# A change to a kernel

A Trainium2 kernel in raw Bass. Each change is traced through the code before it is run; then its result is given, and at the end why.

## The inputs

The reference program's inputs, by name, type and shape:

~~~text
L0_attn_x: float32 [2, 1024, 256]
L0_attn_Wq: float32 [256, 256]
L0_attn_Wk: float32 [256, 256]
L0_attn_Wv: float32 [256, 256]
L0_attn_Wo: float32 [256, 256]
L0_ffn_w_gate_up: float32 [2048, 256]
L0_ffn_w_down: float32 [256, 1024]
L1_attn_Wq: float32 [2048, 256]
L1_attn_Wk: float32 [512, 256]
L1_attn_Wv: float32 [512, 256]
L1_attn_Wo: float32 [256, 2048]
L1_attn_Wkc: float32 [32, 128]
L1_attn_Wgslc: float32 [16, 256]
L1_attn_Wgswa: float32 [16, 256]
L1_ffn_w_gate: float32 [1024, 256]
L1_ffn_w_up: float32 [1024, 256]
L1_ffn_w_down: float32 [256, 1024]
L2_attn_W_in: float32 [256, 4640]
L2_attn_b_in: float32 [4640]
L2_attn_conv_w: float32 [2560, 4]
L2_attn_conv_b: float32 [2560]
L2_attn_A_log: float32 [32]
L2_attn_D_param: float32 [32]
L2_attn_dt_bias: float32 [32]
L2_attn_norm_w: float32 [2048]
L2_attn_W_out: float32 [2048, 256]
L2_attn_b_out: float32 [256]
L2_attn_mup_vector: float32 [4640]
L2_ffn_w1: float32 [704, 256]
L2_ffn_w2: float32 [704, 256]
L2_ffn_w3: float32 [256, 704]
L3_attn_Ws: float32 [256, 32]
L3_attn_Wa: float32 [256, 32]
L3_attn_Wo: float32 [256, 256]
L3_attn_bo: float32 [256]
L3_ffn_router_w: float32 [256, 16]
L3_ffn_W1: float32 [16, 256, 512]
L3_ffn_W2: float32 [16, 512, 256]
~~~

## The kernel

This version passes the check below. Parts that the changes do not touch are left out, as marked.

~~~python
import numpy as np
from contextlib import ExitStack
import concourse.bass as bass
# ... lines 4 to 9 stand in the diff
T = 2048
NT = 16
# ... lines 12 to 17 stand in the diff
    def wait(self, tokens):
        for sem, value in tokens:
            if value > self.seen.get(id(sem), 0):
                self.seen[id(sem)] = value
                self.queue.append(lambda e, s=sem, v=value: e.wait_ge(s, v))
    def __call__(self, f, *tokens, mark=True):
        self.wait(flat(tokens))
        if not mark:
            self.queue.append(f)
            return None
        self.count += 1
        self.queue.append(lambda e, s=self.sem: f(e).then_inc(s, 1))
        return (self.sem, self.count)
    def last(self):
        return (self.sem, self.count)
def flat(tokens):
    for t in tokens:
        if t is None:
            continue
        if isinstance(t, list):
            yield from flat(t)
        else:
            yield t
class Ring:
    def __init__(self, bufs):
        self.bufs, self.free, self.at = bufs, [[] for _ in bufs], -1
    def take(self):
        self.at = (self.at + 1) % len(self.bufs)
        return self.at, self.bufs[self.at], self.free[self.at]
    def done(self, i, *tokens):
        self.free[i] = list(flat(tokens))
class Banks:
    def __init__(self, view, n):
        self.view, self.n, self.free, self.at = view, n, [[] for _ in range(n)], 0
    def take(self, two=True):
        w = 2 if two else 1
        self.at += self.at % w
        i = self.at % self.n
        self.at = i + w
        at = slice(i, i + w)
        return at, self.view[:, i * 512:(i + w) * 512], [self.free[j] for j in range(i, i + w)]
    def done(self, at, *tokens):
        for j in range(at.start, at.stop):
            self.free[j] = list(flat(tokens))
class K:
    def __init__(self, nc, ctx, ins, outs):
        self.nc, self.ins, self.outs = nc, ins, outs
        self.A = ctx.enter_context(nc.sbuf_tensor("arena", [128, END], F32))
        self.PS = ctx.enter_context(nc.psum_tensor("ps", [128, 8, 512], F32))
        mk = lambda n: ctx.enter_context(nc.semaphore(n))
        self.pe = Lane("pe", mk("s_pe"))
        self.act = Lane("act", mk("s_act"))
        self.dve = Lane("dve", mk("s_dve"))
        self.pool = Lane("pool", mk("s_pool"))
        self.sp = Lane("sp", mk("s_sp"))
# ... lines 73 to 78 stand in the diff
        v = self.A[:, at:at + n]
        if len(shape) == 2:
            v = v.rearrange("p (a b) -> p a b", a=shape[0])
        elif len(shape) == 3:
            v = v.rearrange("p (a b c) -> p a b c", a=shape[0], b=shape[1])
        return v
    def dma(self, name, out, in_, *tokens, lane=None):
        if name not in self.dsem:
            self.dsem[name] = [self.mk("d_" + name), 0]
        s = self.dsem[name]
        s[1] += 16
        (lane or self.sp)(lambda e, sem=s[0]: e.dma_start(out, in_).then_inc(sem, 16), *tokens, mark=False)
        return (s[0], s[1])
    def barrier(self):
        lanes = [self.pe, self.act, self.dve, self.pool]
        marks = [l.last() for l in lanes]
        for l in lanes + [self.sp]:
            l.wait(marks)
    def consts(self):
        pool, dve = self.pool, self.dve
        self.ident = self.sb(CONST0, 128)
        self.mask = self.sb(CONST0 + 128, 128)
        self.ones = self.sb(CONST0 + 256, 128)
        self.eps = self.sb(CONST0 + 384, 1)
        self.eps8 = self.sb(CONST0 + 385, 1)
        self.zero1 = self.sb(CONST0 + 386, 1)
        self.misc = CONST0 + 400
        t0 = pool(lambda e: e.memset(self.ident, 0.0))
        t1 = pool(lambda e: e.memset(self.mask, 0.0))
        pool(lambda e: e.memset(self.ones, 1.0))
        pool(lambda e: e.memset(self.eps, 1e-5))
        pool(lambda e: e.memset(self.zero1, 0.0))
        pool(lambda e: e.affine_select(out=self.ident, in_=self.ident, compare_op=ALU.not_equal, fill=1.0,
                                       base=0, pattern=[[-1, 128]], channel_multiplier=1), t0)
        t = pool(lambda e: e.affine_select(out=self.mask, in_=self.mask, compare_op=ALU.is_ge, fill=NEG,
# ... lines 114 to 125 stand in the diff
            t = dve(lambda e, i=i: e.bn_aggr(mv[:, i, :], st[:, i, :]), t)
        t = act(lambda e: e.activation(sd, mv[:, :, 1], ACT.Sqrt, bias=self.eps), t)
        trs = dve(lambda e: e.reciprocal(sd, sd), t)
        tl = []
        tm = self.dve.last()
        for i0 in range(0, NT, 4):
            pend = []
            (b0, p0, f0), (b1, p1, f1) = ps.take(), ps.take()
            for i in range(i0, i0 + 4):
                if XN is None:
                    k, xn, fr = tmp.take()
                else:
                    xn, fr = XN[:, i, :], []
                t = dve(lambda e, i=i, xn=xn: e.tensor_scalar(xn, X[:, i, :], mv[:, i, 0:1], sd[:, i:i + 1],
                                                              ALU.subtract, ALU.mult), trs, tm, fr)
                for c, (p, f) in enumerate(((p0, f0), (p1, f1))):
                    t2 = pe(lambda e, p=p, xn=xn, c=c, j=i - i0: e.transpose(
                        p[:, j * 128:j * 128 + 128], xn[:, c * 128:c * 128 + 128], self.ident), t, f)
                if XN is None:
                    tmp.done(k, t2)
            a = act(lambda e, p=p0, i0=i0: e.activation(XNT[:, 0, i0 * 128:i0 * 128 + 512], p, ACT.Copy), t2)
            b = dve(lambda e, p=p1, i0=i0: e.tensor_copy(XNT[:, 1, i0 * 128:i0 * 128 + 512], p), t2)
            ps.done(b0, a)
            ps.done(b1, b)
            tl += [a, b]
        return tl
    def flush(self):
        for f in self.later:
            f()
        self.later = []
    def proj(self, ps, lhsT, rhs, n, nk, *tokens):
        for k in range(nk):
            t = self.pe(lambda e, k=k, a=lhsT(k), b=rhs(k): e.matmul(ps, a, b, start=(k == 0), stop=(k == nk - 1)),
                        *tokens, mark=(k == nk - 1))
        return t
    def project_add(self, X, first, n, ring, lhsT, rhs, nk, *tokens):
        for i in range(0, n, 2):
            pi, p, pf = ring.take()
            for j in range(2):
                t = self.proj(p[:, j * 256:j * 256 + 256], lambda k: lhsT(i + j, k), rhs, 256, nk, pf, *tokens)
            x = X[:, first + i:first + i + 2, :]
            t2 = self.dve(lambda e, p=p, x=x: e.tensor_tensor(x, x, p.rearrange("p (a b) -> p a b", a=2), ALU.add), t)
            ring.done(pi, t2)
        return t
    def ffn(self, X, XNT, nf, wg, wu, wd, rows, gate, work, tw, out_scale=None):
        pe, act, dve = self.pe, self.act, self.dve
        g_r = Ring([self.PS[:, i, :] for i in (0, 1)])
        u_r = Ring([self.PS[:, i, :] for i in (2, 3)])
        d_r = Ring([self.PS[:, i, :] for i in (4, 5, 6, 7)])
        tmp = Ring([self.sb(work + 512 * i, 512) for i in range(3)])
        H = Ring([self.sb(work + 1536 + 512 * nf * i, nf, 512) for i in range(2)])
        def up(tt):
            hi, h, hf = H.take()
            done = []
            tok = slice(tt * 512, tt * 512 + 512)
            for f in range(nf):
                r = rows(f)
                gi, g, gf = g_r.take()
                ui, u, uf = u_r.take()
                tg = self.proj(g[:r, :], lambda k: wg(k, f), lambda k: XNT[:, k, tok], 512, 2, gf, tw)
                tu = self.proj(u[:r, :], lambda k: wu(k, f), lambda k: XNT[:, k, tok], 512, 2, uf, tw)
                ti, s, sf = tmp.take()
                ta = act(lambda e, s=s, g=g, r=r: e.activation(s[:r, :], g[:r, :], gate), tg, sf)
                g_r.done(gi, ta)
                td = dve(lambda e, s=s, u=u, r=r, f=f: e.tensor_tensor(h[:r, f, :], s[:r, :], u[:r, :], ALU.mult),
                         ta, tu, hf)
                u_r.done(ui, td)
                tmp.done(ti, td)
            return tt, hi, h, td
        def down(tt, hi, h, th):
            t = self.project_add(X, tt * 4, 4, d_r, lambda i, k: h[:rows(k), k, i * 128:i * 128 + 128],
                                 lambda k: wd(k)[:rows(k), :], nf, th, tw)
            H.done(hi, t)
        prev = None
        for tt in range(4):
            cur = up(tt)
            if prev:
                down(*prev)
            prev = cur
        down(*prev)
    def attend(self, units, nh, work, score, scale, pscale, pv, rings, npt=4, after=None):
        pe, act, dve, pool = self.pe, self.act, self.dve, self.pool
        s_r, t_r = rings
# ... lines 209 to 213 left out
        def scores(n, u, h):
            qt = u[-1]
# ... lines 216 to 218 left out
            for c in range(0, nk, 512):
                w = min(512, nk - c)
                t = pe(lambda e, c=c, w=w: e.matmul(s[:, c:c + w], q, k(c, c + w), start=True, stop=True), sf, tk,
                       mark=(c + 512 >= nk))
# ... lines 223 to 225 left out
            st = self.sb(small + (n % 2) * 32, 4, 8)
# ... lines 227 to 246 left out
        def blocks(n, u, tp):
            qt = u[-1]
            P = PB[n % 2]
            pts = {}
            def tr(j):
                ti, tp_, tf = t_r.take()
# ... lines 253 to 255 left out
                pi, PT, pf = PTr.take()
# ... lines 257 to 266 left out
            def mul(j):
                pi, PT, t2 = pts[j]
# ... lines 269 to 277 left out
        for n, u in enumerate(units):
            tp = []
# ... lines 280 to 300 left out
    def layer0(self, X, XNT):
        pe, act, dve, pool = self.pe, self.act, self.dve, self.pool
        I = self.ins
        Wq, Wa, Wb = (self.sb(WA0 + 1024 * i, 2, 512) for i in range(3))
        Wv = self.sb(WA0 + 3072, 2, 256)
        Wo = self.sb(WA0 + 4096, 4, 256)
        Tq, Tc, Ts = (self.sb(WA0 + 5120 + 1024 * i, 1024) for i in range(3))
        tmp = Ring([self.sb(WA0 + 8192 + 512 * i, 512) for i in range(2)])
        Wgu = self.sb(WF0, 2, 2048)
        Wd = self.sb(WF0 + 4096, 8, 256)
        tw = [self.dma("w_a", Wq, I["l0_wq"]), self.dma("w_a", Wa, I["l0_wa"]), self.dma("w_a", Wb, I["l0_wb"]),
# ... lines 312 to 315 left out
        self.barrier()
# ... lines 317 to 320 left out
        work = WK0 + 13312
        s_r = Banks(self.PS[:, 0:4, :].rearrange("p a b -> p (a b)"), 4)
        t_r = Ring([self.PS[:, i, :] for i in (4, 5, 6)])
        o_r = Ring([self.PS[:, 7, :]])
# ... lines 325 to 327 left out
        def make_qk(b, ht):
            free = state.get("qfree")
            done = []
            for tt in range(2):
                tok = slice(b * 1024 + tt * 512, b * 1024 + tt * 512 + 512)
                o = slice(tt * 512, tt * 512 + 512)
                W = slice(ht * 128, ht * 128 + 128)
                si, s, sf = s_r.take()
                ta = self.proj(s[:, 0:512], lambda k: Wa[:, k, W], lambda k: XNT[:, k, tok], 512, 2, sf, tw)
                tb = self.proj(s[:, 512:1024], lambda k: Wb[:, k, W], lambda k: XNT[:, k, tok], 512, 2, sf, tw)
                ti, tm, tf_ = tmp.take()
                t1 = dve(lambda e, s=s, o=o: e.tensor_tensor(Kt[:, o], s[:, 0:512], Tc[:, o], ALU.mult), ta, free)
                t2 = dve(lambda e, s=s, o=o, tm=tm: e.tensor_tensor(tm, s[:, 512:1024], Ts[:, o], ALU.mult), tb, tf_)
# ... lines 341 to 352 left out
        def make_v(b):
            for i in range(8):
                oi, o, of = t_r.take()
                tok = slice(b * 1024 + i * 128, b * 1024 + i * 128 + 128)
# ... lines 357 to 361 left out
        cur = {}
        def score(u, h):
            b, ht, qt = u
# ... lines 365 to 370 left out
        def pv(u, j, PT, t2):
            b, ht, qt = u
            if j == 0:
                cur["o"] = o_r.take()
            oi, o, of = cur["o"]
# ... lines 376 to 395 left out
        units = [(b, ht, qt) for b in range(2) for ht in range(4) for qt in range(8)]
        self.attend(units, 4, work, score, 1.0, lambda u, h: None, pv, (s_r, t_r), 3, after_score)
        self.barrier()
# ... lines 399 to 401 left out
        self.barrier()
    def layer1(self, X, XNT):
        pe, act, dve, pool = self.pe, self.act, self.dve, self.pool
        I = self.ins
        Wq = self.sb(WA0, 2, 2048)
        Wk, Wv = self.sb(WA0 + 4096, 2, 512), self.sb(WA0 + 5120, 2, 512)
        Wo = self.sb(WA0 + 6144, 16, 256)
        Tc, Ts = self.sb(WA0 + 10240, 1024), self.sb(WA0 + 11264, 1024)
        Wg = self.sb(WA0 + 12288, 2, 32)
        tmp = Ring([self.sb(EX0 + 512 * i, 512) for i in range(2)])
        Wgu = self.sb(WF0, 2, 2048)
        Wd = self.sb(WF0 + 4096, 8, 256)
        for dst, src in ((Wq, "l1_wq"), (Wk, "l1_wk"), (Wv, "l1_wv"), (Wo, "l1_wo"), (Tc, "l1_tc"), (Ts, "l1_ts"),
                         (Wg, "l1_wg")):
            tw = self.dma("w_a", dst, I[src])
# ... lines 417 to 419 left out
        self.barrier()
# ... lines 421 to 424 left out
        G = self.sb(WK0 + 13312, 16, 16)
        work = WK0 + 13568
        s_r = Banks(self.PS[:, 0:4, :].rearrange("p a b -> p (a b)"), 4)
        t_r = Ring([self.PS[:, i, :] for i in (4, 5, 6)])
        o_r = Ring([self.PS[:, 7, :]])
        state, cur = {}, {}
# ... lines 431 to 436 left out
        tg = dve(lambda e: e.tensor_tensor(G, sg[:, :, 0:16], sg[:, :, 16:32], ALU.add), t)
        state["sg"] = tg
        act.wait([tg])
        scale = float(np.float32(1.0) / np.sqrt(np.float32(128.0)))
        def rotate(W, dst, b, tt, *free):
# ... lines 442 to 448 left out
            t2 = dve(lambda e: e.tensor_tensor(tm[64:128, :], s[0:64, 0:512], Ts[0:64, o], ALU.mult), t, tf_)
# ... lines 450 to 506 left out
        units = [(b, g, qt) for b in range(2) for g in range(4) for qt in range(8)]
        self.attend(units, 4, work, score, 1.0,
                    lambda u, h: G[:, u[0] * 8 + u[2], u[1] * 4 + h:u[1] * 4 + h + 1], pv, (s_r, t_r), 3, after_score)
        self.barrier()
# ... lines 511 to 513 left out
        self.barrier()
    def layer2(self, X, XNT):
        pe, act, dve, pool = self.pe, self.act, self.dve, self.pool
        I = self.ins
# ... lines 518 to 531 left out
        for dst, src in ((Win, "l2_win"), (Wout, "l2_wout"), (vec, "l2_vec"), (dv, "l2_dt"), (bout, "l2_bout")):
# ... lines 533 to 539 left out
        self.barrier()
# ... lines 541 to 550 left out
        Y = self.sb(WK0 + 16400, 2, 1024)
# ... lines 552 to 565 left out
        W = [self.sb(WK0 + 512 * i, 16, 32) for i in range(6)]
# ... lines 567 to 574 left out
        te = act(lambda e: e.activation(W[2], W[1], ACT.Exp), t)
# ... lines 576 to 585 left out
        t2 = dve(lambda e: e.tensor_scalar(W[0], W[0], 0.0, None, ALU.max), tv)
# ... lines 587 to 607 left out
        self.barrier()
        def raw(col, tile, slot, b, *free):
            for tt in range(2):
                tok = slice(b * 1024 + tt * 512, b * 1024 + tt * 512 + 512)
# ... lines 612 to 646 left out
        def conv_x(b, g):
            XC = XCs[g % 2]
# ... lines 649 to 658 left out
        def prep(b, g, c4):
# ... lines 660 to 664 left out
            def load():
                q = slice(32 * gg, 32 * gg + 32)
                for r in range(4):
                    S_["crep"] = self.dma("crep%d" % c4, Crep[32 * r:32 * r + 32, w5], BC[q, ct, w5], S_["bc"],
                                          last.get(("crep", c4)))
                if c4 == 0:
                    gi, sg, gf = sel.take()
                    S_["sg"] = (gi, sg, pool(lambda e: e.tensor_copy(sg.rearrange("p (a b) -> p a b", a=4),
                        self.ident[:, 32 + 4 * g:36 + 4 * g].unsqueeze(2).broadcast_to([128, 4, 32])), gf))
# ... lines 674 to 682 left out
            def cp():
                gi, sg, tsg = S_["sg"]
# ... lines 685 to 709 left out
        def main(b, g, c4):
            XC = XCs[g % 2]
            bt, ct = g // 4, 2 + g // 4
            q = slice(32 * (g % 4), 32 * (g % 4) + 32)
            L = {}
# ... lines 715 to 718 left out
            def one(c):
                o = slice(c * 128, c * 128 + 128)
                di, bd, df = Bd.take()
# ... lines 722 to 727 left out
                tm = dve(lambda e: e.tensor_tensor(LT[:, :, c, :], LT[:, :, c, :],
# ... lines 729 to 731 left out
                if c < 7:
                    si, sp_, sf = sR.take()
                    for h in range(4):
                        tS = pe(lambda e, h=h: e.matmul(sp_[32 * h:32 * h + 32, :], bd[:, h, :],
                                XD[:, c, h * 64:h * 64 + 64], start=True, stop=True), tbd, S_["txd", c], sf,
                                mark=(h == 3))
# ... lines 738 to 741 left out
            def two(c):
# ... lines 743 to 757 left out
                if c < 7:
                    si, sp_, tS = L["s", c]
                    hi, hn, hf = Hb.take()
                    for h in range(4):
                        qq, cc = slice(32 * h, 32 * h + 32), slice(64 * h, 64 * h + 64)
                        if c == 0:
                            th = dve(lambda e, qq=qq, cc=cc: e.tensor_copy(hn[qq, cc], sp_[qq, :]), tS, hf)
                        else:
                            th = dve(lambda e, qq=qq, cc=cc: e.scalar_tensor_tensor(hn[qq, cc], hcur[0][qq, cc],
# ... lines 767 to 770 left out
            def gate(s):
                tile = 2 * g + s
                tok = slice(b * 1024 + c4 * 512, b * 1024 + c4 * 512 + 512)
# ... lines 774 to 781 left out
            def end(s):
# ... lines 783 to 785 left out
                yi, y, _ = L["y"][s]
                t1 = dve(lambda e: e.scalar_tensor_tensor(Y[:, s, w5], XC[:, s, w5], Dv[:, tile:tile + 1], y, ALU.mult,
                                                          ALU.add), L["t"], last.get(("y", c4)))
                yR.done(yi, t1)
                t2 = dve(lambda e: e.tensor_tensor(Y[:, s, w5], Y[:, s, w5], z, ALU.mult), t1, tz)
# ... lines 791 to 799 left out
        def final(b, g, c4):
            w5 = slice(c4 * 512, c4 * 512 + 512)
            L = {}
# ... lines 803 to 805 left out
            def var():
                ai, p, af = aR.take()
                for i in range(4):
                    for s in range(2):
                        qi, sq, tq = L["q", s]
                        t = pe(lambda e, i=i, s=s, sq=sq: e.matmul(p[:, 2 * i:2 * i + 2],
                               sq[:, i * 128:i * 128 + 128], self.ones[:, 0:2], start=(s == 0), stop=(s == 1)), tq, af)
# ... lines 813 to 815 left out
                t = dve(lambda e: e.tensor_scalar(r, p[:, 0:8], 1.0 / 256.0, 1e-5, ALU.mult, ALU.add), t, rf)
# ... lines 817 to 819 left out
            def out(i):
                ri, r, tr = L["r"]
                ai, p, af = aR.take()
                ty = [S_["fin", c4, 0], S_["fin", c4, 1]]
                for j in range(2):
                    c = c4 * 512 + (i + j) * 128
                    t = self.proj(p[:, j * 256:j * 256 + 256], lambda k: Y[:, k, c:c + 128],
                                  lambda k: Wout[:, 2 * g + k, :], 256, 2, af, ty)
                for j in range(2):
                    x = X[:, b * 8 + c4 * 4 + i + j, :]
                    t2 = dve(lambda e, x=x, j=j: e.scalar_tensor_tensor(x, p[:, j * 256:j * 256 + 256],
                             r[:, 2 * (i + j):2 * (i + j) + 1], x, ALU.mult, ALU.add), t, tr)
# ... lines 832 to 837 left out
        for n, (b, g, c4) in enumerate(halves):
            if (g, c4) == (0, 0):
                last["bc"] = [last.get(k) for k in (("main", 1), ("crep", 0), ("crep", 1))]
                conv_bc(b)
                if b == 0:
                    merge(conv_x(b, g))
                merge(prep(b, g, 0))
            nxt = halves[n + 1] if n + 1 < len(halves) else None
            lists = [main(b, g, c4)]
            if nxt and nxt != (1, 0, 0):
                lists.append(prep(*nxt))
            if c4 == 0 and n + 2 < len(halves):
                lists.append(conv_x(*halves[n + 2][:2]))
            if n:
                lists.append(final(*halves[n - 1]))
            merge(*lists)
        merge(final(*halves[-1]))
        self.barrier()
        st = self.sb(WK0, 8)
        tmp = self.sb(WK0 + 512, 1408)
        ps = Ring([self.PS[:, i, :] for i in (0, 1)])
        tf = self.dma("w_f", W3, I["l2_w3"])
        dve.wait([tf])
        for n, w in enumerate((W12[:, :, 0:704], W12[:, :, 704:1408], W3)):
            cols = 768 if n == 2 else 704
            axis = AX.XY
            t = dve(lambda e, n=n, w=w: e.tensor_reduce(st[:, n:n + 1], w, AX.XY, ALU.add, apply_absolute_value=True))
            pi, p, pf = ps.take()
            t = pe(lambda e, n=n, p=p: e.matmul(p[:, 0:1], self.ones, st[:, n:n + 1], start=True, stop=True), t, pf)
            t = dve(lambda e, p=p: e.tensor_scalar(st[:, 3:4], p[:, 0:1], 1.0 / 180224.0, 1e-8, ALU.mult, ALU.add), t)
            ps.done(pi, t)
            t1 = dve(lambda e: e.tensor_scalar(st[:, 4:5], st[:, 3:4], 0.5, None, ALU.mult), t)
            t2 = dve(lambda e: e.tensor_scalar(st[:, 5:6], st[:, 3:4], -0.5, None, ALU.mult), t)
            a, k = (6, 256) if n == 2 else (2, 704)
            tm = tmp[:, 0:1408] if n < 2 else self.sb(WK0 + 512, 1536)
            tm = tm.rearrange("p (a b) -> p a b", a=a)
            t = dve(lambda e, w=w, tm=tm: e.tensor_scalar(tm, w, st[:, 5:6], None, ALU.is_lt), t1, t2)
            t = dve(lambda e, w=w, tm=tm: e.scalar_tensor_tensor(w, w, st[:, 4:5], tm, ALU.is_gt, ALU.subtract), t)
        self.barrier()
        r = lambda f: 64 if f == 5 else 128
        self.ffn(X, XNT, 6, lambda k, f: W12[:, k, f * 128:f * 128 + r(f)],
                 lambda k, f: W12[:, k, 704 + f * 128:704 + f * 128 + r(f)], lambda k: W3[:, k, :],
                 r, ACT.Sigmoid, WK0, tf)
        self.barrier()
# ... lines 882 to 962 stand in the diff
                cur["o"] = o_r.take()
            oi, o, of = cur["o"]
            t = pe(lambda e: e.matmul(o[:, 0:256], PT, XN[:, b * 8 + j, :], start=(j == 0), stop=(j == qt)), t2, of)
            if j == qt:
                st = self.sb(self.misc + (qt % 2) * 32, 4, 8)
                ni, n, nf = nb.take()
                tr = dve(lambda e: e.reciprocal(st[:, 2, 0:1], st[:, 1, 0:1]), t)
                ta = dve(lambda e: e.tensor_scalar(n[:, 0:256], o[:, 0:256], st[:, 2, 0:1], None, ALU.mult), tr, nf)
                o_r.done(oi, ta)
                oi, o, of = o_r.take()
                for c in range(2):
                    tb = pe(lambda e, c=c, o=o: e.transpose(o[:, c * 128:c * 128 + 128], n[:, c * 128:c * 128 + 128],
                                                            self.ident), ta, of)
                tc = act(lambda e, o=o: e.activation(n[:, 256:512], o[:, 0:256], ACT.Copy), tb)
                o_r.done(oi, tc)
                oi, o, of = o_r.take()
                td = self.proj(o[:, 0:256], lambda k: n[:, 256 + k * 128:384 + k * 128], lambda k: Wo[:, k, :], 256, 2,
                               of, tc)
                nb.done(ni, td)
# ... lines 982 to 1034 stand in the diff
        block = ctx.enter_context(nc.Block())
        X = k.sb(X0, 16, 256)
        XNT = k.sb(XNT0, 2, 2048)
        tx = k.dma("x", X, ins["x"])
# ... lines 1039 to 1044 stand in the diff
        k.sp.wait([to])
        @block.sync
        def _(e):
            for f in k.sp.queue:
                f(e)
        @block.tensor
        def _(e):
            for f in k.pe.queue:
                f(e)
        @block.scalar
        def _(e):
            for f in k.act.queue:
                f(e)
        @block.vector
        def _(e):
            for f in k.dve.queue:
                f(e)
        @block.gpsimd
        def _(e):
            for f in k.pool.queue:
                f(e)
def kmajor(w):
    k, n = w.shape
    return np.ascontiguousarray(w.reshape(k // 128, 128, n).transpose(1, 0, 2))
def rope(n, d):
    inv = (np.float32(1.0) / np.power(np.float32(10000.0), np.arange(d // 2, dtype=np.float32) / np.float32(d // 2)))
    ang = np.arange(n, dtype=np.float32)[:, None] * inv.astype(np.float32)[None, :]
    return np.cos(ang).T.astype(np.float32), np.sin(ang).T.astype(np.float32)
def layout(i):
    a = {}
    a["x"] = np.ascontiguousarray(i["L0_attn_x"].reshape(16, 128, 256).transpose(1, 0, 2))
    h = np.arange(16)[:, None] * 16
    lo, hi = np.arange(8), np.arange(8, 16)
    iq = (h + np.concatenate([lo, hi, hi, lo])[None]).ravel()
    ia = (h + np.concatenate([lo, hi, lo, hi])[None]).ravel()
    ib = (h + np.concatenate([hi, lo, hi, lo])[None]).ravel()
    a["l0_wq"] = kmajor(i["L0_attn_Wq"].T[:, iq])
    a["l0_wa"] = kmajor(i["L0_attn_Wk"].T[:, ia])
    a["l0_wb"] = kmajor(i["L0_attn_Wk"].T[:, ib])
    a["l0_wv"] = kmajor(i["L0_attn_Wv"].T)
    wo = np.zeros((16, 32, 256), np.float32)
    wo[:, :16, :] = i["L0_attn_Wo"].T.reshape(16, 16, 256)
    a["l0_wo"] = kmajor(wo.reshape(512, 256))
    c, s = rope(1024, 16)
    q = np.float32(0.25)
    a["l0_tq"] = np.tile(np.concatenate([c, c, -s, s]) * q, (4, 1))
    a["l0_tc"] = np.tile(np.concatenate([c, c, c, c]), (4, 1))
    a["l0_ts"] = np.tile(np.concatenate([-s, s, -s, s]), (4, 1))
    a["l0_wgu"] = kmajor(i["L0_ffn_w_gate_up"].T)
    a["l0_wd"] = kmajor(i["L0_ffn_w_down"].T)
    a["l1_wq"] = kmajor(i["L1_attn_Wq"].T)
    a["l1_wk"] = kmajor(i["L1_attn_Wk"].T)
    a["l1_wv"] = kmajor(i["L1_attn_Wv"].T)
    a["l1_wo"] = kmajor(i["L1_attn_Wo"].T)
    a["l1_wg"] = kmajor(np.concatenate([i["L1_attn_Wgslc"].T, i["L1_attn_Wgswa"].T], axis=1))
    c, s = rope(1024, 128)
    a["l1_tc"] = np.concatenate([c, c])
    a["l1_ts"] = np.concatenate([s, -s])
    a["l1_wgu"] = kmajor(np.concatenate([i["L1_ffn_w_gate"].T, i["L1_ffn_w_up"].T], axis=1))
    a["l1_wd"] = kmajor(i["L1_ffn_w_down"].T)
    a["l2_win"] = kmajor(i["L2_attn_W_in"])
    a["l2_wout"] = kmajor(i["L2_attn_W_out"])
    col = lambda v, n: v.reshape(n, 128).T
    cw = i["L2_attn_conv_w"].reshape(20, 128, 4).transpose(1, 0, 2).reshape(128, 80)
    a["l2_vec"] = np.concatenate([col(i["L2_attn_mup_vector"][:4608], 36), col(i["L2_attn_b_in"][:4608], 36), cw,
                                  col(i["L2_attn_conv_b"], 20), col(np.repeat(i["L2_attn_D_param"], 64), 16),
                                  col(i["L2_attn_norm_w"], 16)], axis=1)
    a["l2_dt"] = np.broadcast_to(np.stack([i["L2_attn_b_in"][4608:], i["L2_attn_mup_vector"][4608:],
# ... lines 1113 to 1115 left out
    w3 = np.zeros((768, 256), np.float32)
# ... lines 1117 to 1125 left out
def kernel(**inputs):
# ... lines 1127 to 1131 left out
    ins = {k: nc.dram_tensor(k, v.shape, mybir.dt.from_np(v.dtype), kind="ExternalInput").ap()
# ... lines 1133 to 1137 left out
~~~

## The check

Each version is built for the chip and then run in the instruction-level simulator with its race detector on. The run must end, and the outputs must be finite and agree with the reference within bounds. A version can fail by a data race, a semaphore race, a deadlock, NaN or inf, wrong values, a read of memory that it has not written, or a refusal by the build. The simulator fills memory that was never written with NaN and refuses most reads of bytes that still belong to an earlier tile.

## Change 1, to the kernel above

~~~diff
--- before.py
+++ after.py
@@ -4,6 +4,7 @@
 from concourse import mybir
 F32 = mybir.dt.float32
 U32 = mybir.dt.uint32
+I32 = mybir.dt.int32
 ALU = mybir.AluOpType
 ACT = mybir.ActivationFunctionType
 AX = mybir.AxisListType
@@ -12,6 +13,8 @@
 D = 256
 NEG = -1.0e30
 X0, XNT0, CONST0, WA0, WF0, WK0, EX0, END = 0, 4096, 8192, 9216, 22528, 28672, 52000, 53200
+EW0 = END - 14 * 2048
+SLOTS = (2 * T + 16 * 127) // 128
 class Lane:
     def __init__(self, name, sem):
         self.name, self.sem, self.count, self.seen, self.queue = name, sem, 0, {}, []
@@ -73,6 +76,8 @@
         self.mk = mk
         self.dsem = {}
         self.later = []
+        self.xg = nc.dram_tensor("xg", (SLOTS * 128, 256), F32, kind="Internal").ap()
+        self.yg = nc.dram_tensor("yg", (SLOTS * 128, 256), F32, kind="Internal").ap()
     def sb(self, at, *shape):
         n = int(np.prod(shape))
         assert at + n <= END
@@ -114,12 +119,12 @@
                                            base=0, pattern=[[-1, 128]], channel_multiplier=1), t1)
         for l in (self.pe, self.act, self.dve, self.pool):
             l.wait([t])
-    def norm(self, X, XNT, XN=None):
+    def norm(self, X, XNT, XN=None, work=WK0):
         pe, act, dve = self.pe, self.act, self.dve
-        st = self.sb(WK0, 16, 6)
-        mv = self.sb(WK0 + 96, 16, 2)
-        sd = self.sb(WK0 + 128, 16)
-        tmp = Ring([self.sb(WK0 + 256 + 256 * i, 256) for i in range(4)])
+        st = self.sb(work, 16, 6)
+        mv = self.sb(work + 96, 16, 2)
+        sd = self.sb(work + 128, 16)
+        tmp = Ring([self.sb(work + 256 + 256 * i, 256) for i in range(4)])
         ps = Ring([self.PS[:, i, :] for i in range(8)])
         for i in range(NT):
             t = dve(lambda e, i=i: e.bn_stats(st[:, i, :], X[:, i, :]))
@@ -882,81 +887,139 @@
     def layer3(self, X, XNT):
         pe, act, dve, pool = self.pe, self.act, self.dve, self.pool
         I = self.ins
-        Wsa = self.sb(WA0, 2, 64)
-        Wo = self.sb(WA0 + 128, 2, 256)
-        bo = self.sb(WA0 + 640, 256)
-        Wr = self.sb(WA0 + 896, 2, 16)
-        XN = self.sb(WA0 + 1024, 16, 256)
-        QT, KT = self.sb(WA0 + 5120, 2048), self.sb(WA0 + 7168, 2048)
+        P0 = WA0
+        Wsa = self.sb(P0, 2, 64)
+        Wo = self.sb(P0 + 128, 2, 256)
+        bo = self.sb(P0 + 640, 256)
+        Wr = self.sb(P0 + 896, 2, 16)
+        XN = self.sb(P0 + 1024, 16, 256)
+        QT, KT = self.sb(P0 + 5120, 1024), self.sb(P0 + 6144, 1024)
+        AW = P0 + 7168
+        MW = AW + 3584
+        PR = self.sb(MW + 4352, 16, 2)
+        idx = self.sb(MW + 4384, 2, 16)
+        tcol = self.sb(MW + 4416, SLOTS)
+        assert MW + 4352 + 208 == EW0
         for dst, src in ((Wsa, "l3_wsa"), (Wo, "l3_wo"), (bo, "l3_bo"), (Wr, "l3_wr")):
             tw = self.dma("w_a", dst, I[src])
-        E1 = Ring([self.sb(WF0 + 2048 * i, 2, 512) for i in range(3)])
-        E2 = [self.sb(WF0 + 2048 * i + 1024, 4, 256) for i in range(3)]
-        te = {}
-        def load(e):
-            i, w1, free = E1.take()
-            self.dma(f"e{i}", w1, I["l3_w1"][:, e], free)
-            te[e] = (i, w1, E2[i], self.dma(f"e{i}", E2[i], I["l3_w2"][:, e], free))
-        for e in range(3):
+        te = []
+        def load(e, *tokens):
+            at = EW0 + 2048 * e if e < 14 else XNT0 + 2048 * (e - 14)
+            self.dma("exp", self.sb(at, 2, 512), I["l3_w1"][:, e], *tokens)
+            te[:] = [self.dma("exp", self.sb(at + 1024, 4, 256), I["l3_w2"][:, e], *tokens)]
+        self.barrier()
+        for e in range(14):
             load(e)
-        self.norm(X, XNT, XN)
+        self.norm(X, XNT, XN, AW)
         for i in range(NT):
             pool(lambda e, i=i: e.tensor_tensor(X[:, i, :], X[:, i, :], bo, ALU.add), tw, dve.last())
         self.barrier()
         s_r = Banks(self.PS[:, 0:4, :].rearrange("p a b -> p (a b)"), 4)
         t_r = Ring([self.PS[:, i, :] for i in (4, 5, 6)])
         o_r = Ring([self.PS[:, 7, :]])
-        LG = self.sb(WK0, 16, 16)
-        M8 = self.sb(WK0 + 256, 16, 8)
-        I8 = self.sb(WK0 + 384, 16, 8)
-        IF = self.sb(WK0 + 512, 16, 2)
-        PR = self.sb(WK0 + 544, 16, 2)
-        io = self.sb(WK0 + 576, 16)
-        C = self.sb(WK0 + 1024, 16, 16)
-        C2 = self.sb(WK0 + 1280, 16, 16)
+        w3 = [128, 16, 16]
+        LG, O1, O2, pre, cnt, cmp_ = (self.sb(MW + 256 * i, 16, 16) for i in range(6))
+        base = self.sb(MW + 1536, 17, 16)
+        M8 = self.sb(MW + 1808, 16, 8)
+        I8 = self.sb(MW + 1936, 16, 8)
+        IF = self.sb(MW + 2064, 16, 2)
+        io = self.sb(MW + 2096, 16)
+        io128 = self.sb(MW + 2112, 16)
+        io47 = self.sb(MW + 2128, SLOTS)
+        upper = self.sb(MW + 2176, 128)
+        ne, inc, st0 = (self.sb(MW + 2304 + 16 * i, 16) for i in range(3))
+        fidx = self.sb(MW + 2352, 2, 16)
+        ft, ft2 = self.sb(MW + 2384, SLOTS), self.sb(MW + 2432, SLOTS)
+        big = self.sb(MW + 2480, SLOTS, 16)
+        for dst, m, n in ((io, 1, 16), (io128, 128, 16), (io47, 1, SLOTS)):
+            pool(lambda e, dst=dst, m=m, n=n: e.iota(dst, pattern=[[m, n]], base=0, channel_multiplier=0,
+                                                     allow_small_or_imprecise_dtypes=True))
+        t = pool(lambda e: e.memset(upper, 1.0))
+        tio = pool(lambda e: e.affine_select(out=upper, in_=upper, compare_op=ALU.is_ge, fill=0.0, base=-1,
+                                             pattern=[[1, 128]], channel_multiplier=-1), t)
         oi, o, of = o_r.take()
         for i in range(NT):
             t = self.proj(o[:, i * 16:i * 16 + 16], lambda k: XNT[:, k, i * 128:i * 128 + 128], lambda k: Wr[:, k, :],
                           16, 2, of, tw)
-        t = dve(lambda e: e.tensor_copy(LG, o[:, 0:256].rearrange("p (a b) -> p a b", a=16)), t)
+        t = dve(lambda e, o=o: e.tensor_copy(LG, o[:, 0:256].rearrange("p (a b) -> p a b", a=16)), t)
         o_r.done(oi, t)
-        tio = pool(lambda e: e.iota(io, pattern=[[1, 16]], base=0, channel_multiplier=0,
-                                    allow_small_or_imprecise_dtypes=True))
         for i in range(NT):
             t1 = dve(lambda e, i=i: e.max(M8[:, i, :], LG[:, i, :]), t)
             t2 = dve(lambda e, i=i: e.max_index(I8[:, i, :].bitcast(U32), M8[:, i, :], LG[:, i, :]), t1)
         ti = dve(lambda e: e.tensor_copy(IF, I8[:, :, 0:2].bitcast(U32)), t2)
+        iob = io.unsqueeze(1).broadcast_to(w3)
+        for n, c in enumerate((O1, O2)):
+            t = dve(lambda e, n=n, c=c: e.tensor_tensor(c, iob, IF[:, :, n:n + 1].broadcast_to(w3), ALU.is_equal),
+                    ti, tio)
+        tO = dve(lambda e: e.tensor_tensor(LG, O1, O2, ALU.add), t)
+        both = LG.rearrange("p a b -> p (a b)")
+        oi, o, of = o_r.take()
+        t = pe(lambda e, o=o: e.matmul(o[:, 0:256], upper, both, start=True, stop=True), tO, tio, of)
+        t = pe(lambda e, o=o: e.matmul(o[:, 256:512], self.ones, both, start=True, stop=True))
+        t = dve(lambda e, o=o: e.tensor_copy(pre, o[:, 0:256].rearrange("p (a b) -> p a b", a=16)), t)
+        t = dve(lambda e, o=o: e.tensor_copy(cnt, o[:, 256:512].rearrange("p (a b) -> p a b", a=16)), t)
+        o_r.done(oi, t)
+        t = dve(lambda e: e.memset(base[:, 0, :], 0.0), t)
+        for i in range(NT):
+            t = dve(lambda e, i=i: e.tensor_tensor(base[:, i + 1, :], base[:, i, :], cnt[:, i, :], ALU.add), t)
+        t = dve(lambda e: e.tensor_tensor(cmp_, base[:, 16, :].unsqueeze(2).broadcast_to(w3),
+                                          io128.unsqueeze(1).broadcast_to(w3), ALU.is_gt), t)
+        t = dve(lambda e: e.tensor_reduce(ne, cmp_, AX.X, ALU.add), t)
+        t = dve(lambda e: e.tensor_tensor_scan(inc, self.ones[:, 0:16], ne, 0.0, ALU.mult, ALU.add), t)
+        tn = t
+        t = dve(lambda e: e.tensor_tensor(st0, inc, ne, ALU.subtract), t)
+        t = dve(lambda e: e.tensor_scalar(st0, st0, 128.0, None, ALU.mult), t)
+        t = dve(lambda e: e.tensor_tensor(pre, pre, base[:, 0:16, :], ALU.add), t)
+        t = dve(lambda e: e.tensor_tensor(pre, pre, st0.unsqueeze(1).broadcast_to(w3), ALU.add), t)
+        for n, c in enumerate((O1, O2)):
+            t2 = dve(lambda e, c=c: e.tensor_tensor(c, c, pre, ALU.mult), t)
+            t2 = dve(lambda e, n=n, c=c: e.tensor_reduce(fidx[:, n, :], c, AX.X, ALU.add), t2)
+        tidx = dve(lambda e: e.tensor_copy(idx.bitcast(U32), fidx), t2)
+        w47 = [128, SLOTS, 16]
+        t = dve(lambda e: e.tensor_tensor(big, io47.unsqueeze(2).broadcast_to(w47),
+                                          inc.unsqueeze(1).broadcast_to(w47), ALU.is_ge), tn)
+        t = dve(lambda e: e.tensor_reduce(ft, big, AX.X, ALU.add), t)
+        t = dve(lambda e: e.tensor_scalar(ft, ft, 15.0, None, ALU.min), t)
+        t = dve(lambda e: e.tensor_scalar(ft2, ft, 13.5, float(XNT0 - EW0 - 28672), ALU.is_ge, ALU.mult), t)
+        t = dve(lambda e: e.tensor_scalar(ft, ft, 2048.0, float(EW0), ALU.mult, ALU.add), t)
+        t = dve(lambda e: e.tensor_tensor(ft, ft, ft2, ALU.add), t)
+        tcl = dve(lambda e: e.tensor_copy(tcol.bitcast(I32), ft), t)
         t = dve(lambda e: e.tensor_tensor(PR[:, :, 1], M8[:, :, 1], M8[:, :, 0], ALU.subtract), t1)
         tx = act(lambda e: e.activation(PR[:, :, 1], PR[:, :, 1], ACT.Exp), t)
         t = dve(lambda e: e.tensor_scalar(PR[:, :, 0], PR[:, :, 1], 1.0, None, ALU.add), tx)
         t = dve(lambda e: e.reciprocal(PR[:, :, 0], PR[:, :, 0]), t)
         tp = dve(lambda e: e.tensor_tensor(PR[:, :, 1], PR[:, :, 1], PR[:, :, 0], ALU.mult), t)
-        w3 = [128, 16, 16]
-        iob = io.unsqueeze(1).broadcast_to(w3)
-        tt_ = []
-        for n, c in enumerate((C, C2)):
-            t = dve(lambda e, n=n, c=c: e.tensor_tensor(c, iob, IF[:, :, n:n + 1].broadcast_to(w3), ALU.is_equal),
-                    ti, tio)
-            t = dve(lambda e, n=n, c=c: e.tensor_tensor(c, c, PR[:, :, n:n + 1].broadcast_to(w3), ALU.mult), t, tp)
-            tt_.append(t)
-        tC = dve(lambda e: e.tensor_tensor(C, C, C2, ALU.add), tt_)
+        row = lambda n, i: bass.IndirectOffsetOnAxis(ap=idx[:, n, i:i + 1].bitcast(U32), axis=0)
+        for i in range(NT):
+            for n in range(2):
+                tsc = self.indirect("scatter", self.xg, row(n, i), XN[:, i, :], None, tidx, self.tclear)
         tq = []
         for tt in range(4):
             si, s, sf = s_r.take()
             k5 = slice(tt * 512, tt * 512 + 512)
             t = self.proj(s[0:64, 0:512], lambda k: Wsa[:, k, :], lambda k: XNT[:, k, k5], 512, 2, sf)
-            t1 = act(lambda e, s=s, k5=k5: e.activation(QT[0:32, k5], s[0:32, 0:512], ACT.Copy), t)
-            t2 = act(lambda e, s=s, k5=k5: e.activation(KT[0:32, k5], s[32:64, 0:512], ACT.Copy,
-                                                        scale=float(np.float32(1.0 / np.sqrt(32)))), t)
+            r = slice(32 * (tt // 2), 32 * (tt // 2) + 32)
+            kb = slice((tt % 2) * 512, (tt % 2) * 512 + 512)
+            t1 = act(lambda e, s=s, r=r, kb=kb: e.activation(QT[r, kb], s[0:32, 0:512], ACT.Copy), t)
+            t2 = act(lambda e, s=s, r=r, kb=kb: e.activation(KT[r, kb], s[32:64, 0:512], ACT.Copy,
+                                                             scale=float(np.float32(1.0 / np.sqrt(32)))), t)
             s_r.done(si, t2)
             tq.append(t2)
-        work = WK0 + 2048
-        nb = Ring([self.sb(WK0 + 8192 + 512 * i, 512) for i in range(2)])
+        load(14, t)
+        load(15, t)
+        nb = Ring([self.sb(AW + 2560 + 512 * i, 512) for i in range(2)])
+        YT = self.sb(EW0, 2, 16, 256)
         cur = {}
+        tg = {}
+        def combine(i):
+            t = None
+            for n in range(2):
+                t = dve(lambda e, n=n: e.scalar_tensor_tensor(X[:, i, :], YT[:, n, i, :], PR[:, i, n:n + 1],
+                                                              X[:, i, :], ALU.mult, ALU.add), tg[i // 4], t, tp)
         def score(u, h):
             b, qt = u
-            o = b * 1024
-            return (QT[0:32, o + qt * 128:o + qt * 128 + 128], lambda c0, c1: KT[0:32, o + c0:o + c1], tq)
+            r = slice(32 * b, 32 * b + 32)
+            return QT[r, qt * 128:qt * 128 + 128], lambda c0, c1: KT[r, c0:c1], tq
         def pv(u, j, PT, t2):
             b, qt = u
             if j == 0:
@@ -982,53 +1045,107 @@
                 x = X[:, b * 8 + qt, :]
                 tf = dve(lambda e, o=o: e.tensor_tensor(x, x, o[:, 0:256], ALU.add), td)
                 o_r.done(oi, tf)
+                if b == 1 and qt >= 4:
+                    for i in range(4 * qt - 16, 4 * qt - 12):
+                        combine(i)
             return t
-        units = [(b, qt) for b in range(2) for qt in range(8)]
-        self.attend(units, 1, work, score, 1.0, None, pv, (s_r, t_r), 4)
-        self.barrier()
-        self.experts(X, XNT, C, te, load, E1)
-    def experts(self, X, XNT, C, te, load, E1):
+        self.attend([(0, qt) for qt in range(8)], 1, AW, score, 1.0, None, pv, (s_r, t_r), 4)
+        self.barrier()
+        ty = self.experts(MW, tcol, [tcl, te], tsc)
+        self.barrier()
+        for i in range(NT):
+            for n in range(2):
+                tg[i // 4] = self.indirect(f"gather{i // 4}", YT[:, n, i, :], None, self.yg, row(n, i), ty)
+        self.attend([(1, qt) for qt in range(8)], 1, AW, score, 1.0, None, pv, (s_r, t_r), 4)
+    def indirect(self, name, out, oo, in_, io, *tokens):
+        if name not in self.dsem:
+            self.dsem[name] = [self.mk("d_" + name), 0]
+        s = self.dsem[name]
+        s[1] += 16
+        self.pool(lambda e, sem=s[0]: e.indirect_dma_start(out, oo, in_, io).then_inc(sem, 16), *tokens, mark=False)
+        return (s[0], s[1])
+    def clear(self):
+        zero = self.sb(CONST0 + 784, 128)
+        t = self.pool(lambda e: e.memset(zero, 0.0))
+        n = SLOTS * 2
+        return self.dma("clear", self.xg.rearrange("(p a) (b c) -> p (a b) c", p=128, c=128),
+                        zero.unsqueeze(1).broadcast_to([128, n, 128]), t)
+    def experts(self, at, tcol, tw, tsc):
         pe, act, dve = self.pe, self.act, self.dve
-        g_r = Ring([self.PS[:, i, :] for i in range(4)])
-        d_r = Ring([self.PS[:, i, :] for i in range(4, 8)])
-        H = Ring([self.sb(WK0 + 2048 + 2048 * i, 4, 512) for i in range(3)])
-        def up(e_, tt):
-            i, w1, w2, tw = te[e_]
-            hi, h, hf = H.take()
-            tok = slice(tt * 512, tt * 512 + 512)
-            ta = []
-            for f in range(4):
-                gi, g, gf = g_r.take()
-                t = self.proj(g, lambda k: w1[:, k, f * 128:f * 128 + 128], lambda k: XNT[:, k, tok], 512, 2, gf, tw)
-                t = act(lambda e, g=g, f=f: e.activation(h[:, f, :], g, ACT.Silu), t, hf)
-                g_r.done(gi, t)
-                ta.append(t)
-            return e_, tt, hi, h, ta
-        def down(e_, tt, hi, h, ta):
-            i, w1, w2, tw = te[e_]
-            for j in range(0, 4, 2):
-                di, d, df = d_r.take()
-                for m in range(2):
-                    t = self.proj(d[:, m * 256:m * 256 + 256],
-                                  lambda k: h[:, k, (j + m) * 128:(j + m) * 128 + 128], lambda k: w2[:, k, :], 256, 4,
-                                  df, ta)
-                for m in range(2):
-                    x = tt * 4 + j + m
-                    t2 = dve(lambda e, d=d, m=m, x=x: e.scalar_tensor_tensor(X[:, x, :], d[:, m * 256:m * 256 + 256],
-                             C[:, x, e_:e_ + 1], X[:, x, :], ALU.mult, ALU.add), t)
-                d_r.done(di, t2)
-            H.done(hi, t)
-            if tt == 3 and e_ + 3 < 16:
-                E1.done(i, t)
-                load(e_ + 3)
-        prev = None
-        for e_ in range(16):
-            for tt in range(4):
-                cur = up(e_, tt)
-                if prev:
-                    down(*prev)
-                prev = cur
-        down(*prev)
+        G = Ring([self.sb(at + 256 * i, 256) for i in range(3)])
+        XT = Ring([self.sb(at + 768 + 256 * i, 256) for i in range(3)])
+        H = Ring([self.sb(at + 1536 + 512 * i, 512) for i in range(2)])
+        HT = Ring([self.sb(at + 2560 + 512 * i, 512) for i in range(2)])
+        Y = Ring([self.sb(at + 3584 + 256 * i, 256) for i in range(3)])
+        x_r, g_r, h_r, y_r = (Ring([self.PS[:, i, :] for i in (j, j + 1)]) for j in (0, 2, 4, 6))
+        tiles = [{} for _ in range(SLOTS)]
+        col = {}
+        out = [None] * 3
+        def fetch(s):
+            d = tiles[s]
+            d["gi"], d["g"], free = G.take()
+            d["tg"] = self.dma(f"xg{d['gi']}", d["g"], self.xg[s * 128:s * 128 + 128, :], tsc, free)
+        def turn_x(s):
+            d = tiles[s]
+            pi, p, pf = x_r.take()
+            for k in range(2):
+                t = pe(lambda e, k=k: e.transpose(p[:, k * 128:k * 128 + 128], d["g"][:, k * 128:k * 128 + 128],
+                                                  self.ident), d["tg"], pf, mark=(k == 1))
+            G.done(d["gi"], t)
+            d["xi"], d["xt"], free = XT.take()
+            d["tx"] = dve(lambda e: e.tensor_copy(d["xt"], p[:, 0:256]), t, free)
+            x_r.done(pi, d["tx"])
+            if s + 3 < SLOTS:
+                fetch(s + 3)
+        def pick(e, s):
+            col[s] = e.value_load(tcol[0:1, s:s + 1].bitcast(I32), min_val=XNT0, max_val=EW0 + 13 * 2048)
+        def up(s):
+            d = tiles[s]
+            pi, p, pf = g_r.take()
+            pe(lambda e: pick(e, s), tw, mark=False)
+            for k in range(2):
+                t = pe(lambda e, k=k: e.matmul(p, d["xt"][:, k * 128:k * 128 + 128],
+                                               self.A[:, bass.ds(col[s] + k * 512, 512)], start=(k == 0),
+                                               stop=(k == 1)), d["tx"], pf, mark=(k == 1))
+            XT.done(d["xi"], t)
+            d["hi"], d["h"], free = H.take()
+            d["th"] = act(lambda e: e.activation(d["h"], p, ACT.Silu), t, free)
+            g_r.done(pi, d["th"])
+        def turn_h(s):
+            d = tiles[s]
+            pi, p, pf = h_r.take()
+            for k in range(4):
+                t = pe(lambda e, k=k: e.transpose(p[:, k * 128:k * 128 + 128], d["h"][:, k * 128:k * 128 + 128],
+                                                  self.ident), d["th"], pf, mark=(k == 3))
+            H.done(d["hi"], t)
+            d["ti"], d["ht"], free = HT.take()
+            d["tt"] = dve(lambda e: e.tensor_copy(d["ht"], p), t, free)
+            h_r.done(pi, d["tt"])
+        def down(s):
+            d = tiles[s]
+            pi, p, pf = y_r.take()
+            for k in range(4):
+                t = pe(lambda e, k=k: e.matmul(p[:, 0:256], d["ht"][:, k * 128:k * 128 + 128],
+                                               self.A[:, bass.ds(col[s] + 1024 + k * 256, 256)], start=(k == 0),
+                                               stop=(k == 3)), d["tt"], pf, mark=(k == 3))
+            HT.done(d["ti"], t)
+            yi, y, free = Y.take()
+            t = act(lambda e: e.activation(y, p[:, 0:256], ACT.Copy), t, free)
+            y_r.done(pi, t)
+            out[yi] = self.dma(f"yg{yi}", self.yg[s * 128:s * 128 + 128, :], y, t)
+            Y.done(yi, out[yi])
+        for s in range(3):
+            fetch(s)
+        for n in range(-2, SLOTS + 1):
+            if n + 2 < SLOTS:
+                turn_x(n + 2)
+            if 0 <= n + 1 < SLOTS:
+                up(n + 1)
+            if 0 <= n < SLOTS:
+                turn_h(n)
+            if n >= 1:
+                down(n - 1)
+        return out
 def build(nc, ins, outs, first=0, layers=4):
     with ExitStack() as ctx:
         k = K(nc, ctx, ins, outs)
@@ -1039,6 +1156,8 @@
         k.consts()
         k.dve.wait([tx])
         for n in range(first, layers):
+            if n == max(first, 1):
+                k.tclear = k.clear()
             (k.layer0, k.layer1, k.layer2, k.layer3)[n](X, XNT)
         k.barrier()
         to = k.dma("out", outs["out"], X)
~~~

### Trace

1. The diff, hunk by hunk.
- Adds `I32`, `EW0 = END - 14 * 2048` and `SLOTS`.
- `K.__init__` makes DRAM tensors `xg` and `yg`.
- `norm` takes a work address.
- `layer3` gets a new SBUF map, resident expert weights on semaphore `exp`, a routing table (`idx`, `tcol`), an indirect scatter, QT/KT with batches on partitions 0:32 and 32:64, a split attention, gathers and `combine`.
- `experts` becomes 47 gathered tiles with a register-held weight column on PE.
- `build` calls `clear` before layer 1, or before the first layer if that is later.

2. Space, in words of the arena. EW0 = 53200 - 28672 = 24528. P0 = 9216, AW = 16384, MW = 19968. The assertion gives 19968 + 4352 + 208 = 24528, so it holds. PR is 24320..24352, idx 24352..24384, tcol 24384..24431. Experts 0..13 end at 53200 = END. Experts 14 and 15 fill 4096..8192, exactly XNT. Inside MW: six 256-word tiles to 1536, base to 1808, M8 to 1936, I8 to 2064, IF to 2096, io to 2112, io128 to 2128, io47 to 2175, upper to 2304, three of 16 to 2352, fidx to 2384, ft to 2431, ft2 to 2479, big to 3232. Nothing overlaps.

3. Does attention fit below `nb` at AW+2560? The allocation lines of `attend` are left out, so its extent cannot be confirmed. AW+2560 plus two times 512 ends at AW+3584 = MW.

4. Initial loads. `w_a` follows layer 2's closing `self.barrier()`, where sp waits on all four compute lanes. The new barrier precedes the 14 expert loads. Each load adds 32 to `exp`, 512 after expert 15. `te[:] =` mutates the list, and `[tcl, te]` is read after load(15), so the wait is for 512, all transfers. No partial count is waited on.

5. Are experts 14 and 15 loaded over a live XNT? `load(14, t)` uses `t` from the last `self.proj` of tt=3. PE's count then covers the router projections and all four QT/KT projections. Printed later code reads XN, QT and KT, not XNT. The PE token closes it.

6. Routing constants on Pool. `upper` keeps 1 where -1 - p + j >= 0, so j > p. The matmul contracts over p and yields a sum over p < m, an exclusive prefix. `tio` is the last Pool token, so its count covers the iotas. The affine_select waits on its memset, as Pool needs for a dependency.

7. DVE table chain. O1 waits `ti, tio`. LG is overwritten by `tO` after max_index, which `ti` waited for. PE writes o[:, 0:256] and 256:512 of bank 7 with start=True twice. The Trainium skill's PSUM page says first_mm clears bits, not data, so the first half stays. DVE reads both after the second token.
base: trip 0 writes row 1, trip 7 row 8, trip 15 row 16, each waiting on the previous. ne = number of m with total > 128m, which is ceil(total/128), up to 16 for 2048 tokens. inc is the running sum, and st0 = 128(inc - ne). Row = st0 + base + prefix is unique, since a token's two experts differ. Tiles total at most floor(6128/128) = 47.

8. `fidx` and `tcol`. The second multiply waits only on `t`, the finished `pre`. `tidx` waits on the last reduce, whose DVE count includes the first. For slot s the count of inc <= s gives the expert, clamped to 15. Expert 13: 24528 + 26624 = 51152, equal to max_val. Expert 14: 53200 - 49104 = 4096; expert 15: 6144. All are exact in fp32. The ft2 read of ft precedes its overwrite, which waits.

9. Is padding in xg unwritten? `clear` maps (6016, 256) to [128, 94, 128], and the source broadcast has the same shape. `zero` is CONST0+784..912, below WA0. Its memset is waited for. Other users of `misc` are partly left out; none printed reaches it. Scatter waits `self.tclear`, so zeroing and rows are ordered. The 32 scatters name distinct rows and share one semaphore, waited only at 512. `fetch` waits `tsc`.

10. QT/KT. tt=0,1 go to partitions 0:32, tt=2,3 to 32:64, columns 0 and 512. Both matmul operands for b=1 start at partition 32, a legal row position. Score writes use banks 0..3 while K=128 transposes use 4..7, so different row tiles do not share a bank.

11. Experts' buffers. G, XT, H, HT, Y end at MW+4352, just below PR. The barrier after the first attention protects the reused table region, and idx and tcol lie above it.
First trips: n=-2 turns tile 0 and fetches 3; n=-1 turns 1 and runs up(0); n=0 turns 2, up(1), turn_h(0); n=1 adds down(0). Middle, n=20: turn 22, up 21, turn_h 20, down 19. Last, n=47: down(46). Fetch 46 occurs in turn_x(43).

12. Ring reuse there. Fetch 3 reuses G slot 0 after the PE transpose token. XT slot 0 returns after up(0), HT after down, H after turn_h. PSUM pairs 0-1, 2-3, 4-5, 6-7 return on DVE or ACT tokens. yg slot 0 is rewritten by ACT only after its DMA token, and the next DMA waits on ACT, so no increments of two transfers mix. Every token is created earlier in build order, which rules out a cycle.

13. Register column. `pick` waits `tw` and runs in the PE queue before the lambdas that use `col[s]`. The two w1 reads are col and col+512, 512 wide. w2 reads start at col+1024 and end at col+2048, at most END. Per-dictionary `d` and per-call `p` avoid late binding. Are 47 value loads within the register supply? The constructor lines are left out, and the Trainium skill does not say. This stays an exposure at build, not a shown fault.

14. Gathers. `ty` holds the final token of yg0, yg1 and yg2, covering all 47 stores. The barrier ends PE's weight reads before YT (8192 words at EW0) is overwritten. Each gather semaphore receives eight transfers and `tg` waits for 128.

15. `combine` against the attention add. qt=4 takes i=0..3; qt=7 takes 12..15. X[15] is written by `tf` at qt=7 just before. Could its first combine read it stale? The second operation of combine(12) waits for the first, whose count exceeds that `tf`, so DVE has seen it before combine(15). X[12] was finished at qt=4, and qt=7's `ta` waits on a later `tr`. The two additions to each X[i] are chained by `t`. PR survives, and `tp` is waited on.

16. Weighing. No printed access is unordered, unwritten or out of range. The riskiest new access is PE's register-addressed weight read; the `pe(lambda e: pick(e, s), tw, mark=False)` wait closes its ordering, and the 512 count closes the data. The remaining exposure is the builder's register handling and the unseen extent of `attend`. The version is forecast to pass.

Verdict before the run: it passes the check (chance of passing: 77 in 100).

### Result

The version passed the check.

## Why change 1 passed

A near version failed with a semaphore race:

~~~text
SemaphoreRace: DVE (I-26900) waits for semaphore $119 d_gather >= 32, which can be met by Pool (I-28494) (incremented it to 16), Pool (I-28497) (incremented it to 32) and also by Pool (I-28584) (incremented it to 496), Pool (I-28587) (incremented it to 512): on hardware the wait may pass after either.
~~~

From that version to this one:

~~~diff
--- before.py
+++ after.py
@@ -1016,5 +1016,5 @@
             for n in range(2):
                 t = dve(lambda e, n=n: e.scalar_tensor_tensor(X[:, i, :], YT[:, n, i, :], PR[:, i, n:n + 1],
-                                                              X[:, i, :], ALU.mult, ALU.add), tg[i], t, tp)
+                                                              X[:, i, :], ALU.mult, ALU.add), tg[i // 4], t, tp)
         def score(u, h):
             b, qt = u
@@ -1056,5 +1056,5 @@
         for i in range(NT):
             for n in range(2):
-                tg[i] = self.indirect("gather", YT[:, n, i, :], None, self.yg, row(n, i), ty)
+                tg[i // 4] = self.indirect(f"gather{i // 4}", YT[:, n, i, :], None, self.yg, row(n, i), ty)
         self.attend([(1, qt) for qt in range(8)], 1, AW, score, 1.0, None, pv, (s_r, t_r), 4)
     def indirect(self, name, out, oo, in_, io, *tokens):
~~~

The result most easily breaks at the 32 gathers into `YT` and at what `combine` waits for.

In the near version all 32 added 16 each to one semaphore, `d_gather`, up to 512, while `tg[i]` held a partial count for every `i` below 15. `combine(0)` waited for 32. The message names that wait: it can be met by the increments to 16 and 32, and also by those to 496 and 512. Its rule is that a wait must not be one that different increments can meet. The skill page on DMA states the same: two DMAs in flight that share a semaphore can fill each other's count, and nothing orders DMAs across the 16 engines. Row 0 of `YT` could then be read before it landed.

In this version `self.indirect(f"gather{i // 4}", ...)` gives four semaphores. Each gets 4 × 2 = 8 gathers, or 128, and `tg[i // 4]` keeps the last token, so `combine` waits for the full 128 of its group. No later gather adds to these semaphores, so no other increment can meet the wait.

`scatter` and `exp`, which many DMAs in flight share as well, are also waited for only in full: `scatter` at 32 × 16 = 512, and `exp` at 16 × 32 = 512.

The trace in hindsight. The forecast was right. Step 14 decided it: eight transfers per gather semaphore and a wait for 128.

Step 10 is false in "so different row tiles do not share a bank". The K=128 QT/KT projections and both batches' scores, at partitions 0 and 32, all use `s_r`, banks 0 to 3. Time separates them: `tq` after the projections, and the barriers between the two attention calls.

Steps 3, 9 and 13 rested partly on left-out lines: the extent of `attend`, other users of `misc`, and register supply. The pass settles that the build accepts the 47 value loads and that the checker finds no conflict in those places. Behaviour on a chip was not run.

To carry over. When many DMAs in flight share a semaphore, check that no wait on it can be met by different increments: a wait for the full total of all transfers issued on it so far, with none added before the wait passes, is safe; otherwise one cure is to split the semaphore by the group that is consumed together.
